# A change to a kernel

A Trainium2 kernel in raw Bass. Each change is traced through the code before it is run; then its result is given, and at the end why.

## The inputs

From the reference program:

~~~python
kernel_name = 'mk_adj_preln_d2_adj_r2_287347'
_drawn_inputs = setup_inputs
def setup_inputs(seed: int=0):
    np.random.seed(seed)
    _w = jnp.asarray
    def _rec_inputs():
        import jax
        import jax.numpy as jnp
        _gk = jax.random.key(seed)
        x = -0.0005207 + 1.001 * jax.random.normal(jax.random.fold_in(_gk, 1), (4096, 128), jnp.float32)
        _w = (1.0 + jnp.arange(4096, dtype=jnp.float32)) ** (-0.5)
        _w = _w / _w.mean()
        _pij = jnp.clip(0.000488281 * _w[:, None] * _w[None, :], 0.0, 1.0)
        _a = jax.random.uniform(jax.random.fold_in(_gk, 2), (4096, 4096)) < _pij
        _af = _a.astype(jnp.float32)
        adj = _af
        return (x, adj)
    x, adj = _rec_inputs()
    def _L0_gnn_setup():
        import jax, jax.numpy as jnp
        import numpy as np
        NEG_INF = -9000000000000000.0
        NEG_SLOPE = 0.2
        key = jax.random.key(seed)
        k1, k2, k3, k4 = jax.random.split(key, 4)
        N, d_in, d_out = (4096, 128, 128)
        x = jax.random.normal(k1, (N, d_in), dtype=jnp.float32)
        adj = jax.random.randint(k2, (N, N), 0, 2).astype(jnp.float32)
        W = jax.random.normal(k3, (d_in, d_out), dtype=jnp.float32) * (1.0 / np.sqrt(d_in))
        a = jax.random.normal(k4, (2 * d_out,), dtype=jnp.float32) * (1.0 / np.sqrt(2 * d_out))
        return {'x': x, 'adj': adj, 'W': W, 'a': a}
    _L0_gnn_all = _L0_gnn_setup()
    _L0_gnn_in = {k: v for k, v in _L0_gnn_all.items() if k in ('W', 'a')}
    del _L0_gnn_all
    def _L1_gnn_setup():
        import jax, jax.numpy as jnp
        import numpy as np
        N = 4096
        D = 128
        CUTOFF = 1.0
        MU = 1.0
        SIGMA = 0.5
        def sensitivity(r, mu, sigma):
            return jnp.exp(-(1.0 / r - 1.0 / mu) ** 2 / (2.0 * sigma * sigma))
        key = jax.random.key(seed)
        k_z, k_d, k_w = jax.random.split(key, 3)
        z = jax.random.normal(k_z, (N, D), dtype=jnp.float32)
        dist_matrix = jax.random.uniform(k_d, (N, N), dtype=jnp.float32) * 2.0 + 0.05
        W = jax.random.normal(k_w, (D, D), dtype=jnp.float32)
        B = jnp.zeros((D,), dtype=jnp.float32)
        return {'z': z, 'dist_matrix': dist_matrix, 'W': W, 'B': B}
    _L1_gnn_all = _L1_gnn_setup()
    _L1_gnn_in = {k: v for k, v in _L1_gnn_all.items() if k in ('W', 'B')}
    del _L1_gnn_all
    return {'x': x, 'adj': adj, 'L0_gnn_W': _L0_gnn_in['W'], 'L0_gnn_a': _L0_gnn_in['a'], 'L1_gnn_W': _L1_gnn_in['W'], 'L1_gnn_B': _L1_gnn_in['B']}
def setup_inputs(seed=0):
    import zlib
    import numpy as np
    out = dict(_drawn_inputs(seed))
    spreads = {'L1_gnn_B': (0.0, 0.1)}
    factors = {}
    for name, (base, spread) in spreads.items():
        noise = np.random.default_rng([zlib.crc32(name.encode()), seed]).standard_normal(out[name].shape)
        drawn = base * np.exp(spread * noise) if base else spread * noise
        out[name] = jnp.asarray(drawn.astype(out[name].dtype))
    for name, factor in factors.items():
        out[name] = (out[name] * factor).astype(out[name].dtype)
    return out
~~~

## The kernel

This version passes the check below. Parts that the changes do not touch are left out, as marked.

~~~python
import concourse.bass as bass
from concourse import mybir
from contextlib import ExitStack
REDUCE_MAX = bass.bass_isa.ReduceOp.max
N, D, P = 4096, 128, 128
NB = N // P
SG = 4
HR = N // SG
KB = HR // P
CC = 4
CW = N // CC
HK = 4
CHUNKS = SG * CC * 2
AR = 6
BW = 512
E1 = D + 1
QA, AA, ONE, WH, SS, DD, TW = 0, 1, 2, 3, 131, 132, 133
XO = 8
BPO = NB // XO
MOMENTS_AHEAD = 3
GB = 4
G0_STEPS = 18
G1_STEPS = 6
RECIPROCAL_MAX = 1.0e18
TINY = 1.0e-30
EPS = 1e-5
SLOPE = 0.2
RANGE = 20.0
MASKED = -3.0e38
BELOW_ONE = 1.0 - 2.0 ** -24
EDGE = 4096.0
TAKEN = -1.0
SKIPPED = 8192.0
GE = 8
RING_GROUPS = 4
LANES = 16
STEPS = SG * CC
def segments(n):
    bounds = {P} | {BW * b for b in range(1, N // BW + 1)}
    low, high = P ** 0.5, N ** 0.5
    for i in range(1, n):
        at = int((low + (high - low) * i / n) ** 2) // 8 * 8
        if all(abs(at - b) >= 16 for b in bounds):
            bounds.add(at)
    bounds = sorted(bounds)
    return [(lo // BW, lo % BW, lo % BW + hi - lo) for lo, hi in zip(bounds, bounds[1:])]
SEGMENTS = [segments(n) for n in (21, 14, 11, 10)]
def chunk(i):
    s = i // (2 * CC)
    first = 1 if s == 0 else s
    return s, (first + i % (2 * CC) // 2) % CC, i % 2
def is_diagonal(i):
    s, c, _ = chunk(i)
    return s == c
def column_step(s):
    return next(n for n in range(CC * s, CC * s + CC) if chunk(2 * n)[1] == 0)
PIECES = [((0, 1, 2, 3), 32), ((4, 5, 6, 7), 24), ((8, 9, 10), 16), ((11,), 8), ((12, 13, 14), 16), ((15,), 8)]
SUPER_OF_PIECE = [steps[0] // CC for steps, _ in PIECES]
GROUPS_OF_PIECE = [slots // GE for _, slots in PIECES]
FIRST_GROUP = [sum(GROUPS_OF_PIECE[:n]) for n in range(len(PIECES))]
GROUPS = sum(GROUPS_OF_PIECE)
PIECE_OF_GROUP = [n for n, g in enumerate(GROUPS_OF_PIECE) for _ in range(g)]
SUPER_OF_GROUP = [SUPER_OF_PIECE[n] for n in PIECE_OF_GROUP]
ROUNDS = GROUPS_OF_PIECE
MAX_SLOTS = max(slots for _, slots in PIECES)
def piece_segments(n):
    s = SUPER_OF_PIECE[n]
    columns = {chunk(2 * step)[1] for step in PIECES[n][0]}
    return [x for x in SEGMENTS[s] if x[0] // 2 in columns]
NCAND = max(len(piece_segments(n)) for n in range(len(PIECES))) * 8
DVE_CHECKED = [0, 1, 2, 4, 6, 10, 11, 14, 18, 20, 23, 25, 27]
ACT_CHECKED = [i for i in range(CHUNKS) if i not in DVE_CHECKED]
CLEARED = 6
CLEANED = [i for i in range(CHUNKS) if is_diagonal(i) and i != CLEARED]
NVC, NAC = len(DVE_CHECKED), len(ACT_CHECKED)
SCAN_AT = {**{2 * n + 2: n for n in range(14)}, 29: 14}
PICK_AT = {8: 0, 16: 1, 22: 2, 24: 3, 29: 4}
PLACE_AT = {8: 0, 16: 1, 22: 2, 25: 3, 29: 4}
DECODE_AT = {9: 0, 17: 1, 23: 2, 26: 3, 30: 4}
HUB_ORDER = [2, 3, 4, 5, 6, 7, 0, 1]
HUB_AT = {6: [0], 7: [1], 9: [2, 3], 10: [4], 11: [5, 6], 12: [7]}
HUB_ROWS_AT = 14
SPREAD_HUB_AT = 16
ROW_SCORES_AT = {9: [(1, 0), (1, 1)], 18: [(2, 0)], 19: [(2, 1)], 23: [(3, 0)], 24: [(3, 1)]}
ROW_WEIGHTS_AT = {10: [(1, 0), (1, 1)], 19: [(2, 0)], 20: [(2, 1)], 24: [(3, 0)], 25: [(3, 1)]}
WEIGH_AT = {13: 0, 15: 1, 17: 2, 19: 3, 21: 4, 23: 5, 26: 6, 28: 7, 30: 8}
SCATTER_AT = {14: 0, 16: 1, 18: 2, 20: 3, 22: 4, 24: 5, 27: 6, 29: 7, 31: 8}
ADD_COLUMNS_AT = {13: 0, 21: 1, 28: 2}
EPILOGUE_AT = {21: 0, 28: 1}
STORE_AT = {23: 0, 30: 1}
def gnn_program(nc, x, adj, w0, a0, w1, b1, out):
    fp32, bf16, fp8, i32, u32 = (mybir.dt.float32, mybir.dt.bfloat16, mybir.dt.float8e4, mybir.dt.int32,
                                 mybir.dt.uint32)
    ALU, ACT, AX = mybir.AluOpType, mybir.ActivationFunctionType, mybir.AxisListType
# ... lines 95 to 97 left out
    out_supers = out.rearrange("(s p k) d -> s p k d", s=SG, p=P, k=KB)
    out_tiles = out.rearrange("(s p k) d -> s k p d", p=P, k=KB)
    table = nc.dram_tensor("node_table", (N, TW), fp32, kind="Internal").ap()
    table_supers = table.rearrange("(s p k) c -> s p k c", s=SG, p=P, k=KB)
    ctx = ExitStack()
    with ctx:
        def sb(name, shape, dt=fp32):
            return ctx.enter_context(nc.sbuf_tensor(name, shape, dt))
        def sem(name):
            return ctx.enter_context(nc.semaphore(name))
        ring = sb("adj_ring", [P, AR, HK * CW])
        x_sb = sb("x_sb", [P, NB, D])
        pool_mem = sb("gathered_rows", [P, RING_GROUPS * GE * TW])
        hT = pool_mem[:, 0:N]
        rows = pool_mem[:, :].rearrange("p (e c) -> p e c", c=TW)
        whe = sb("whe", [P, NB, TW])
# ... lines 114 to 120 left out
        spread = sb("spread", [P, 2, GE * KB, LANES])
        summed = sb("summed", [P, KB, E1])
        outb = sb("outb", [P, KB, D])
# ... lines 124 to 135 left out
        lane_of_p = sb("lane_of_p", [P, LANES])
# ... lines 137 to 152 left out
        w_self = sb("w_self", [P, NB])
# ... lines 154 to 161 left out
        edge_w = sb("edge_w", [P, GE, KB])
        full = sb("full", [P, len(PIECES), 2])
        bad_v = sb("bad_v", [P, NVC])
        signs = sb("signs", [P, NAC])
        sizes = sb("sizes", [P, NAC])
        excess = sb("excess", [P, NAC])
        plain = sb("plain", [P, NAC])
        verdicts = sb("verdicts", [P, 4])
        rden = sb("rden", [P, KB])
        ends = sb("ends", [P, 4])
        ends_all = sb("ends_all", [P, 4])
        neg_dmax = sb("neg_dmax", [P, 1])
        end_max = sb("end_max", [P, 1])
        good = sb("good", [P, 1])
        bad = sb("bad", [P, 1])
        bad_all = sb("bad_all", [P, 1])
        flag = sb("flag", [P, 1], i32)
        s_tile = sb("s_tile", [P, 1])
        top = sb("top", [P, 1])
        top_s = sb("top_s", [P, 1])
        top_l = sb("top_l", [P, 1])
        neg_top = sb("neg_top", [P, 1])
# ... lines 184 to 198 left out
        def hn_block(b):
            return general_mem[:, b % 16 * D:(b % 16 + 1) * D]
        def diagonal_of(i):
            slot = ring[:, i % AR, :]
            return bass.AP(slot.tensor, slot.offset + i % 2 * HK * P, [list(slot.ap[0]), [CW + P, HK], [1, P]])
        bank = [ctx.enter_context(nc.psum_tensor(f"bank{n}", [P, 512], fp32)) for n in range(8)]
        def col_weights(s):
            return hub_w[:, :, :, :].rearrange("p a b i -> p (a b) i") if s == 2 else col_w[:, :, :]
        def word_bank(step, half):
            return bank[2 * (step % 2) + half]
        def acc_of(t):
            return bank[4 + t // 3][:, t % 3 * E1:(t % 3 + 1) * E1]
        w_loaded, a_loaded, hub_whe_loaded = sem("w_loaded"), sem("a_loaded"), sem("hub_whe_loaded")
# ... lines 212 to 232 left out
        picked, removed, full_seen, placed_set, words_done, decode_step, index_set, bits_set, table_stored = (
            sem(n) for n in ("picked", "removed", "full_seen", "placed_set", "words_done", "decode_step", "index_set", "bits_set",
                             "table_stored"))
        gathered = [sem(f"gathered{g}") for g in range(RING_GROUPS)]
        weight_step, spread_set, scattered, acc_read, epilogue_step, finished, stored = (
            sem(n) for n in ("weight_step", "spread_set", "scattered", "acc_read", "epilogue_step", "finished",
                             "stored"))
        verdict_step, bad_reduced, flag_set = sem("verdict_step"), sem("bad_reduced"), sem("flag_set")
        g_w1, g_b1, g_ones, g_loaded, g_diag, g_drow, g_drow_set = (
            sem(n) for n in ("g_w1", "g_b1", "g_ones", "g_loaded", "g_diag", "g_drow", "g_drow_set"))
        g0_vec, g0_exp, g0_tr, g0_ev, g0_mm, g0_std, g0_h2tr, g0_h2T, g0_msg = (
            sem(n) for n in ("g0_vec", "g0_exp", "g0_tr", "g0_ev", "g0_mm", "g0_std", "g0_h2tr",
                             "g0_h2T", "g0_msg"))
        g1_loaded, g1_vec, g1_act, g1_tr, g1_ev, g1_mm, g1_row_free = (
            sem(n) for n in ("g1_loaded", "g1_vec", "g1_act", "g1_tr", "g1_ev", "g1_mm", "g1_row_free"))
        def gathered_upto(g):
            return 16 * GE * (g // RING_GROUPS + 1)
        block = ctx.enter_context(nc.Block())
        @block.sync
        def _(sp):
            sp.dma_start(w0_sb[:, 0:D], w0).then_inc(w_loaded, 16)
            with nc.allow_non_contiguous_dma(reason="256 values"):
                sp.dma_start(a_sb[:, :], a0.rearrange("(c d) -> d c", c=2)).then_inc(a_loaded, 16)
            def load_chunk(i):
                s, c, h = chunk(i)
                sp.dma_start(ring[:, i % AR, :].rearrange("p (k n) -> p k n", k=HK),
                             adj_chunks[s, c, h]).then_inc(adj_ready[i % AR], 16)
            def store(s):
                sp.wait_ge(finished, s + 1)
                sp.dma_start(out_supers[s], outb[:, :, :]).then_inc(stored, 16)
            for o in range(XO):
                sp.dma_start(x_sb[:, o * BPO:(o + 1) * BPO, :], x_octants[o // 2, o % 2]).then_inc(x_loaded[o], 16)
            for i in range(AR):
                load_chunk(i)
            for i in range(AR, CHUNKS):
                old = i - AR
                sp.wait_ge(packed, old + 1)
                if chunk(old)[1] == 0:
                    sp.wait_ge(col_turned, 2 * chunk(old)[0] + chunk(old)[2] + 1)
                if chunk(old)[0] == 0 and chunk(old)[2] == 0:
                    sp.wait_ge(hub_turned, old + 2)
                if old in DVE_CHECKED:
                    sp.wait_ge(checked_v, DVE_CHECKED.index(old) + 1)
                else:
                    sp.wait_ge(checked_a, ACT_CHECKED.index(old) + 1)
                load_chunk(i)
            store(2)
            store(3)
            sp.wait_ge(stored, 16 * SG)
            sp.wait_ge(flag_set, 1)
            general = sp.value_load(flag[0:1, 0:1])
            with sp.If(general != 0):
                sp.dma_start(w1_sb, w1).then_inc(g_w1, 16)
                sp.dma_start(b1_sb, b1.partition_broadcast(P)).then_inc(g_b1, 16)
                def load_row_tile(sup, k):
                    if not (isinstance(sup, int) and sup + k == 0):
                        sp.wait_ge(g0_vec, G0_STEPS * (sup * KB + k - 1) + 1)
                    sp.dma_start(g_adj, adj_tiles[sup, k]).then_inc(g_loaded, 16)
                def store_and_load(sup, k, before):
                    sp.wait_ge(g1_vec, G1_STEPS * (sup * KB + k))
                    sp.dma_start(out_tiles[before], g_out).then_inc(g1_row_free, 16)
                    sp.dma_start(g_adj, adj_tiles[sup, k]).then_inc(g1_loaded, 16)
                for k in range(KB):
                    load_row_tile(0, k)
                with sp.Fori(1, SG) as sup:
                    for k in range(KB):
                        load_row_tile(sup, k)
                sp.nop().then_inc(g1_row_free, 16)
                sp.wait_ge(g0_vec, G0_STEPS * (NB - 1) + 1)
                sp.dma_start(g_adj, adj_tiles[0, 0]).then_inc(g1_loaded, 16)
                for k in range(1, KB):
                    store_and_load(0, k, (0, k - 1))
                with sp.Fori(1, SG) as sup:
                    store_and_load(sup, 0, (sup - 1, KB - 1))
                    for k in range(1, KB):
                        store_and_load(sup, k, (sup, k - 1))
                sp.wait_ge(g1_vec, G1_STEPS * NB)
                sp.dma_start(out_tiles[SG - 1, KB - 1], g_out).then_inc(g1_row_free, 16)
                sp.wait_ge(g1_row_free, 16 * (NB + 1))
        @block.gpsimd
        def _(pool):
            nc.gpsimd.memset(eps_t[:, :], EPS).then_inc(small_set, 1)
            nc.gpsimd.memset(below_one[:, :], BELOW_ONE).then_inc(small_set, 1)
            nc.gpsimd.memset(minus_one[:, :], -1.0).then_inc(small_set, 1)
            pool.wait_ge(ident_set, 1)
            nc.gpsimd.tensor_scalar(offdiag[:, :], ident[:, :], -1.0, 1.0, ALU.mult, ALU.add).then_inc(code_set, 1)
            nc.gpsimd.tensor_copy(ident_bf[:, :], ident[:, :]).then_inc(code_set, 1)
            for k in range(KB):
                nc.gpsimd.tensor_scalar(pack_w[:, k, :], ident[:, :], EDGE * 2 ** k, None, ALU.mult).then_inc(code_set, 1)
            pool.wait_ge(code_set, KB + 2)
            nc.gpsimd.tensor_scalar(codes[0:32, :].rearrange("p (a b) -> p a b", a=16),
                                    iota[0:32, 0:16].rearrange("p (a o) -> p a o", o=1).broadcast_to([32, 16, 32]),
                                    32.0, None, ALU.mult).then_inc(code_set, 1)
            pool.wait_ge(code_set, KB + 3)
            nc.gpsimd.tensor_scalar(codes[32:64, :].rearrange("p (a b) -> p a b", a=16),
                                    iota[32:64, 0:32].rearrange("p (o b) -> p o b", o=1).broadcast_to([32, 16, 32]),
                                    1.0, None, ALU.mult).then_inc(code_set, 1)
            pool.wait_ge(code_set, KB + 4)
            nc.gpsimd.memset(codes[64:128, :], 1.0).then_inc(code_set, 1)
            pool.wait_ge(code_set, KB + 5)
            nc.gpsimd.memset(code_w[0:64, :, :], 1.0 / 32).then_inc(code_set, 1)
            pool.wait_ge(code_set, KB + 6)
            for b in range(N // BW):
                nc.gpsimd.memset(code_w[64:128, b, :], float(BW * b // 64)).then_inc(code_set, 1)
            pool.wait_ge(code_set, KB + 6 + N // BW)
            for k in range(KB):
                nc.gpsimd.memset(bit_mask[:, k:k + 1], 1 << (12 + k)).then_inc(tail_set, 1)
            nc.gpsimd.memset(whe[:, :, ONE], 1.0).then_inc(tail_set, 1)
            nc.gpsimd.memset(pool_mem[:, N:RING_GROUPS * GE * TW], 0.0).then_inc(tail_set, 1)
            pool.wait_ge(ends_step, 4)
            nc.gpsimd.partition_all_reduce(ends_all[:, :], ends[:, :], P,
                                           REDUCE_MAX).then_inc(ends_reduced, 1)
            pool.wait_ge(a_set, 1)
            pool.wait_ge(qa_set, 1)
            pool.wait_ge(tail_set, KB + 2)
            for s in range(SG):
                pool.dma_start(table_supers[s], whe[:, s * KB:(s + 1) * KB, :]).then_inc(table_stored, 16)
            pool.wait_ge(table_stored, 16 * SG)
            pool.dma_start(hub_whe[:, :], table[0:P, :]).then_inc(hub_whe_loaded, 16)
            for g in range(GROUPS):
                n = PIECE_OF_GROUP[g]
                if g == FIRST_GROUP[n]:
                    pool.wait_ge(index_set, n + 1)
                if g < RING_GROUPS:
                    pool.wait_ge(whe_done, 2 * XO)
                else:
                    pool.wait_ge(scattered, g - RING_GROUPS + 1)
                for t in range(GE):
                    at = (g - FIRST_GROUP[n]) * GE + t
                    pool.indirect_dma_start(
                        out=rows[:, g % RING_GROUPS * GE + t, :], out_offset=None, in_=table,
                        in_offset=bass.IndirectOffsetOnAxis(ap=index[:, n % 3, at:at + 1].bitcast(u32), axis=0),
                        bounds_check=N - 1, oob_is_err=False).then_inc(gathered[g % RING_GROUPS], 16)
            pool.wait_ge(verdict_step, 10)
            nc.gpsimd.partition_all_reduce(bad_all[:, :], bad[:, :], P,
                                           REDUCE_MAX).then_inc(bad_reduced, 1)
        @block.tensor
        def _(pe):
            pe.wait_ge(ident_set, 1)
            pe.wait_ge(w_loaded, 16)
            nc.tensor.transpose(bank[7][:, 0:D], w0_sb[:, 0:D], ident[:, :]).then_inc(w0T_done, 1)
            pe.wait_ge(w0T_copied, 1)
            pe.wait_ge(a_loaded, 16)
            nc.tensor.matmul(bank[6][:, 0:2], w0T, a_sb[:, :], start=True, stop=True).then_inc(wa_done, 1)
            def transpose_h(n):
                pe.wait_ge(hn_done, n + 1)
                if n >= 2:
                    pe.wait_ge(hT_copied, n - 1)
                for b in range(4):
                    last = nc.tensor.transpose(bank[4 + n % 2][:, b * P:(b + 1) * P],
                                               hn_block(4 * n + b), ident[:, :])
                last.then_inc(hT_done, 1)
# ... lines 385 to 456 left out
            def lane_scores():
                pe.wait_ge(masks_set, 1)
                pe.wait_ge(s_by_bit_set, 1)
                nc.tensor.matmul(bank[6][:, 0:NB * KB], lane_j, s_by_bit, start=True,
                                 stop=True).then_inc(s_slots_done, 1)
            def row_scores(s, half):
                if s == 0:
                    to = bank[4 + half]
                elif s == 1:
                    pe.wait_ge(col_w_set, 2)
                    to = bank[5 + half]
                else:
                    if half:
                        pe.wait_ge(r_rows_set, 2 * s + 1)
                    else:
                        pe.wait_ge(bits_set, s)
                    to = bank[7]
                for b in range(4):
                    nb = KB * s + 4 * half + b
                    last = nc.tensor.transpose(to[:, b * P:(b + 1) * P], whe[:, nb, SS:SS + 1].broadcast_to([P, P]),
                                               ident[:, :])
                last.then_inc(r_rows_done, 1)
            def hub_group(m):
                pe.wait_ge(hub_w_set, m + 1)
                for b in range(4):
                    last = nc.tensor.matmul(bank[7][:, 0:E1], hub_w[:, m % 2, b, :],
                                            whe[:, 4 * HUB_ORDER[m] + b, ONE:ONE + E1],
                                            start=(m + b == 0), stop=(m + b == XO + 2))
                last.then_inc(hub_added, 1)
            def place(n):
                to = bank[4] if n == 0 else bank[7]
                if n == 0:
                    pe.wait_ge(hub_kept, 2 * CC)
                elif n == 1 or n == 2 or n == 4:
                    pe.wait_ge(col_w_set, 2 * SUPER_OF_PIECE[n] + 2)
                elif n == 3:
                    pe.wait_ge(r_rows_set, 2 * SG)
                else:
                    pe.wait_ge(bits_set, n)
                pe.wait_ge(placed_set, n + 1)
                for g in range(GROUPS_OF_PIECE[n]):
                    last = nc.tensor.matmul(to[:, g * GE:(g + 1) * GE], placed[:, g, :], turn_of_p[:, :],
                                            start=True, stop=True, skip_group_check=True)
                last.then_inc(words_done, 1)
            def add_columns(s):
                pe.wait_ge(col_w_set, 2 * s + 2)
                pe.wait_ge(hub_square_clear, 1)
                pe.wait_ge(hub_whe_loaded, 16)
                if s == 0:
                    pe.wait_ge(r_rows_set, 4)
                    pe.wait_ge(r_slots_set, 1)
                    pe.wait_ge(bits_set, 1)
                else:
                    pe.wait_ge(acc_read, s)
                weights = col_weights(s)
                for t in range(KB):
                    last = nc.tensor.matmul(acc_of(t), weights[:, t, :], hub_whe[:, ONE:ONE + E1], start=(t % 3 == 0),
                                            stop=True, skip_group_check=True)
                last.then_inc(col_added, 1)
            def scatter(g):
                pe.wait_ge(gathered[g % RING_GROUPS], gathered_upto(g))
                pe.wait_ge(spread_set, g + 1)
                for t in range(KB):
                    last = nc.tensor.matmul(acc_of(t), spread[:, g % 2, t * KB:(t + 1) * KB, :],
                                            rows[:, g % RING_GROUPS * GE + t, ONE:ONE + E1], start=False,
                                            stop=True, skip_group_check=True)
                last.then_inc(scattered, 1)
            def spread_hub():
                pe.wait_ge(hub_rows_set, 1)
                where = ident[:, :].rearrange("p (m t) -> p t m", t=KB)
                for t in range(KB):
                    last = nc.tensor.matmul(acc_of(t)[0:P // KB, :], where[:, t, :], hub_rows, start=False,
                                            stop=True, skip_group_check=True)
                last.then_inc(hub_spread, 1)
# ... lines 531 to 556 left out
                    add_columns(ADD_COLUMNS_AT[i])
                if i in SCATTER_AT:
                    scatter(SCATTER_AT[i])
                for s, half in ROW_SCORES_AT.get(i, ()):
                    row_scores(s, half)
            place(len(PIECES) - 1)
            for g in range(len(SCATTER_AT), GROUPS):
                if g == FIRST_GROUP[4]:
                    add_columns(SG - 1)
                scatter(g)
            def general_transposes(tr, ev, t):
                for n in range(8):
                    if n >= 4:
                        pe.wait_ge(ev, t * 8 + n - 3)
                    for b in range(4):
                        jb = 4 * n + b
                        last = nc.tensor.transpose(bank[n % 4][:, b * P:(b + 1) * P],
                                                   g_weight[:, jb * P:(jb + 1) * P], ident[:, :])
                    last.then_inc(tr, 1)
            pe.wait_ge(flag_set, 1)
            general = pe.value_load(flag[0:1, 0:1])
            with pe.If(general != 0):
                pe.wait_ge(g_ones, 1)
                for n in range(8):
                    pe.wait_ge(g_diag, n + 1)
                    if n >= 2:
                        pe.wait_ge(g_drow_set, n - 1)
                    nc.tensor.matmul(bank[n % 2][:, :], ones, g_diag_d, start=True, stop=True).then_inc(g_drow, 1)
                pe.wait_ge(g_drow_set, 8)
                pe.wait_ge(g_w1, 16)
                with pe.Fori(0, NB) as t:
# ... lines 588 to 594 left out
                    pe.wait_ge(g0_vec, G0_STEPS * t + G0_STEPS - 1)
                    nc.tensor.transpose(bank[5][:, 0:P], h2, ident[:, :]).then_inc(g0_h2tr, 1)
                    pe.wait_ge(g0_h2T, t + 1)
                    nc.tensor.matmul(bank[6][:, 0:D], h2T, w1_sb,
                                     start=True, stop=True).then_inc(g0_msg, 1)
                pe.wait_ge(g0_vec, G0_STEPS * NB)
                with pe.Fori(0, NB) as t:
# ... lines 602 to 609 left out
        def _(act):
            act.wait_ge(small_set, 3)
            def deviations(o):
                octant = slice(o * BPO, (o + 1) * BPO)
                act.wait_ge(moments_set, o + 1)
                nc.scalar.activation(std[:, octant], mv[:, octant, 1], ACT.Sqrt,
                                     bias=eps_t[:, :]).then_inc(std_set, 1)
# ... lines 617 to 625 left out
            def rectify(n):
                act.wait_ge(hT_done, n + 1)
                nc.scalar.activation(hT[:, n * 512:(n + 1) * 512], bank[4 + n % 2][:, :],
                                     ACT.Relu).then_inc(hT_copied, 1)
            def copy_projection(n):
                for half in range(2):
                    act.wait_ge(whe_done, 2 * n + half + 1)
                    nb = 4 * n + 2 * half
                    nc.scalar.activation(whe[:, nb:nb + 2, WH:TW],
                                         bank[6 + half][:, 0:2 * (D + 2)].rearrange("p (b n) -> p b n", b=2),
                                         ACT.Copy).then_inc(whe_copied, 1)
            def keep_hub(i):
                c = chunk(i)[1]
                for half in range(2):
                    act.wait_ge(hub_turned, i + half + 1)
                    nc.scalar.activation(hub_mask[:, KB * c + 4 * half:KB * c + 4 * half + 4, :],
                                         bank[4 + half][:, :].rearrange("p (b i) -> p b i", b=4),
                                         ACT.Copy, saturate=False).then_inc(hub_kept, 1)
            def check(i):
                n = ACT_CHECKED.index(i)
# ... lines 646 to 662 left out
            def store(s):
                act.wait_ge(finished, s + 1)
                act.dma_start(out_supers[s], outb[:, :, :]).then_inc(stored, 16)
# ... lines 666 to 700 left out
            def general_copies(tr, ev, t):
                for n in range(8):
                    act.wait_ge(tr, t * 8 + n + 1)
                    nc.scalar.activation(g_wT[:, n * 512:(n + 1) * 512], bank[n % 4][:, :],
                                         ACT.Copy).then_inc(ev, 1)
# ... lines 706 to 729 left out
        def _(dve):
            def mask(ins, n):
                ins.then_inc(mask_step, 1)
                dve.wait_ge(mask_step, n)
# ... lines 734 to 756 left out
            def moments(o):
                blocks = range(o * BPO, (o + 1) * BPO)
                dve.wait_ge(x_loaded[o], 16)
                for b in blocks:
                    last = nc.vector.bn_stats(stats[:, b, :], x_sb[:, b, :])
                last.then_inc(stats_set, 1)
                dve.wait_ge(stats_set, o + 1)
                for b in blocks:
                    last = nc.vector.bn_aggr(mv[:, b, :], stats[:, b, :])
                last.then_inc(moments_set, 1)
            def deviation_inverse(o):
                octant = slice(o * BPO, (o + 1) * BPO)
                dve.wait_ge(std_set, o + 1)
                nc.vector.reciprocal(rstd[:, octant], std[:, octant]).then_inc(rstd_set, 1)
                dve.wait_ge(rstd_set, o + 1)
                nc.vector.scalar_tensor_tensor(shift[:, octant], mv[:, octant, 0], -1.0, rstd[:, octant], ALU.mult,
                                               ALU.mult).then_inc(shift_set, 1)
# ... lines 774 to 784 left out
            def clear_diagonal(i):
                dve.wait_ge(checked_v, DVE_CHECKED.index(i) + 1)
                dve.wait_ge(code_set, 1)
                own = diagonal_of(i)
                nc.vector.tensor_tensor(own, own, offdiag[:, :].rearrange("p (o n) -> p o n", o=1).broadcast_to([P, HK, P]),
                                        ALU.mult).then_inc(diag_cleared, 1)
            def clean_diagonal(i):
                dve.wait_ge(adj_ready[i % AR], (i // AR + 1) * 16)
                dve.wait_ge(code_set, 1)
                if i >= 8:
                    dve.wait_ge(packed, i - 7 if i % 2 == 0 else i - 7)
                nc.vector.tensor_tensor(clean[:, i % 2, :, :], diagonal_of(i),
                                        offdiag[:, :].rearrange("p (o n) -> p o n", o=1).broadcast_to([P, HK, P]),
                                        ALU.mult).then_inc(diag_clean, 1)
            def scan(step):
                s, c, _ = chunk(2 * step)
                n = next(m for m, (steps, _) in enumerate(PIECES) if step in steps)
                mine = piece_segments(n)
                dve.wait_ge(packed, 2 * step + 2)
                if step == PIECES[n][0][0] and n:
                    dve.wait_ge(picked, sum(ROUNDS[:n]))
                for half in range(2):
                    for at, (b, lo, hi) in enumerate(mine):
                        if b == 2 * c + half:
                            last = nc.vector.max(cand[:, at * 8:(at + 1) * 8], word_bank(step, half)[:, lo:hi])
                    last.then_inc(scanned, 1)
            def pick(n):
                last_step = PIECES[n][0][-1]
                w = len(piece_segments(n)) * 8
                dve.wait_ge(scanned, 2 * last_step + 2)
                if n:
                    dve.wait_ge(placed_set, n)
                    dve.wait_ge(full_seen, n)
                nc.vector.tensor_reduce(full[:, n, 0:1], cand[:, 0:w].rearrange("p (g e) -> p g e", e=8)[:, :, 7],
                                        AX.X, ALU.max)
                for r in range(ROUNDS[n]):
                    best = slots[:, 8 * r:8 * r + 8]
                    if r:
                        dve.wait_ge(removed, sum(ROUNDS[:n]) - n + r)
                    nc.vector.max(best, cand[:, 0:w]).then_inc(picked, 1)
                    dve.wait_ge(picked, sum(ROUNDS[:n]) + r + 1)
                    if r + 1 < ROUNDS[n]:
                        nc.vector.match_replace(cand[:, 0:w], best, cand[:, 0:w], TAKEN).then_inc(removed, 1)
                end = 8 * ROUNDS[n]
                if n:
                    dve.wait_ge(words_done, n)
                gs = GROUPS_OF_PIECE[n]
                nc.vector.tensor_tensor(
                    placed[:, 0:gs, :].rearrange("p g (l j) -> p g l j", j=GE),
                    slots[:, 0:end].rearrange("p (g o j) -> p g o j", o=1, j=GE).broadcast_to([P, gs, LANES, GE]),
                    lane_of_p[:, :].rearrange("p (o l q) -> p o l q", o=1, q=1).broadcast_to([P, gs, LANES, GE]),
                    ALU.mult).then_inc(placed_set, 1)
                nc.vector.tensor_scalar(full[:, n, 1:2], slots[:, end - 1:end], 1.0, None, ALU.mult).then_inc(full_seen, 1)
            def decode(n):
                w = 8 * ROUNDS[n]
                source = bank[4] if n == 0 else bank[7]
                if n == 0:
                    dve.wait_ge(tail_set, KB)
                dve.wait_ge(words_done, n + 1)
                if n:
                    dve.wait_ge(index_set, n)
                    dve.wait_ge(bits_set, n)
                nc.vector.tensor_copy(words_i[:, 0:w], source[:, 0:w]).then_inc(decode_step, 1)
                nc.vector.tensor_scalar(empty_i[:, 0:w], source[:, 0:w], EDGE, SKIPPED, ALU.is_lt,
                                        ALU.mult).then_inc(decode_step, 1)
                dve.wait_ge(decode_step, 3 * n + 2)
                if n >= 3:
                    for g in range(FIRST_GROUP[n - 3], FIRST_GROUP[n - 2]):
                        dve.wait_ge(gathered[g % RING_GROUPS], gathered_upto(g))
                nc.vector.scalar_tensor_tensor(index[:, n % 3, 0:w], words_i[:, 0:w], 4095, empty_i[:, 0:w],
                                               ALU.bitwise_and, ALU.bitwise_or).then_inc(index_set, 1)
                if n >= 3:
                    dve.wait_ge(weight_step, 3 * FIRST_GROUP[n - 2])
                nc.vector.tensor_tensor(
                    bits_i[:, n % 3, 0:w, :], words_i[:, 0:w].rearrange("p (e o) -> p e o", o=1).broadcast_to([P, w, KB]),
                    bit_mask[:, :].rearrange("p (o k) -> p o k", o=1).broadcast_to([P, w, KB]),
                    ALU.bitwise_and).then_inc(decode_step, 1)
                dve.wait_ge(decode_step, 3 * n + 3)
                nc.vector.tensor_scalar(bits[:, n % 3, 0:w, :], bits_i[:, n % 3, 0:w, :], 0.0, None,
                                        ALU.is_gt).then_inc(bits_set, 1)
            def weigh(g):
                n, s = PIECE_OF_GROUP[g], SUPER_OF_GROUP[g]
                at = g % RING_GROUPS * GE
                mine = slice((g - FIRST_GROUP[n]) * GE, (g - FIRST_GROUP[n] + 1) * GE)
                if g == 0:
                    dve.wait_ge(r_slots_set, 1)
                dve.wait_ge(bits_set, n + 1)
                dve.wait_ge(gathered[g % RING_GROUPS], gathered_upto(g))
                if g >= 1:
                    dve.wait_ge(spread_set, g)
                nc.vector.tensor_tensor(edge_w[:, :, :], r_slots[:, s * KB:(s + 1) * KB, :],
                                        rows[:, at:at + GE, QA:QA + 1].broadcast_to([P, GE, KB]),
                                        ALU.mult).then_inc(weight_step, 1)
                dve.wait_ge(weight_step, 3 * g + 1)
                nc.vector.tensor_tensor(edge_w[:, :, :], edge_w[:, :, :],
                                        rows[:, at:at + GE, AA:AA + 1].broadcast_to([P, GE, KB]),
                                        ALU.max).then_inc(weight_step, 1)
                dve.wait_ge(weight_step, 3 * g + 2)
                nc.vector.tensor_tensor(edge_w[:, :, :], edge_w[:, :, :], bits[:, n % 3, mine, :],
                                        ALU.mult).then_inc(weight_step, 1)
                dve.wait_ge(weight_step, 3 * g + 3)
                if g >= 2:
                    dve.wait_ge(scattered, g - 1)
                nc.vector.tensor_tensor(
                    spread[:, g % 2, :, :],
                    edge_w[:, :, :].rearrange("p e (k o) -> p (e k) o", o=1).broadcast_to([P, GE * KB, LANES]),
                    lane_of_p[:, :].rearrange("p (o l) -> p o l", o=1).broadcast_to([P, GE * KB, LANES]),
                    ALU.mult).then_inc(spread_set, 1)
            def hub(m):
                n = HUB_ORDER[m]
                if m == 0:
                    dve.wait_ge(r_hub_set, 1)
                    dve.wait_ge(qa_set, 1)
                    dve.wait_ge(a_set, 1)
                dve.wait_ge(hub_kept, 2 * (next(i for i in range(0, 2 * CC, 2) if chunk(i)[1] == n // 2) // 2) + n % 2 + 1)
                if m >= 2:
                    dve.wait_ge(hub_added, m - 1)
                for b in range(4):
                    nb = 4 * n + b
                    last = nc.vector.tensor_scalar(hub_w[:, m % 2, b, :], r_hub[:, :], whe[:, nb, QA:QA + 1],
                                                   whe[:, nb, AA:AA + 1], ALU.mult, ALU.max)
                last.then_inc(hub_scaled, 1)
                dve.wait_ge(hub_scaled, m + 1)
                nc.vector.tensor_tensor(hub_w[:, m % 2, :, :], hub_w[:, m % 2, :, :], hub_mask[:, 4 * n:4 * n + 4, :],
                                        ALU.mult).then_inc(hub_w_set, 1)
            def column(i):
# ... lines 911 to 930 left out
                nc.vector.tensor_tensor(half[:, :, first:HK, :], half[:, :, first:HK, :], turned[:, :, first:HK, :],
                                        ALU.mult).then_inc(col_w_set, 1)
            def epilogue(s):
                dve.wait_ge(scattered, max(g for g in range(GROUPS) if SUPER_OF_GROUP[g] == s) + 1)
                if s == 0:
                    dve.wait_ge(hub_spread, 1)
                dve.wait_ge(checked_v, sum(1 for i in DVE_CHECKED if i <= ([at for at, n in EPILOGUE_AT.items() if n == s] + [CHUNKS])[0]))
                for t in range(KB):
                    nb = s * KB + t
                    last = nc.vector.scalar_tensor_tensor(summed[:, t, :], whe[:, nb, ONE:ONE + E1], w_self[:, nb:nb + 1],
                                                          acc_of(t), ALU.mult, ALU.add)
                last.then_inc(acc_read, 1)
                dve.wait_ge(acc_read, s + 1)
                nc.vector.reciprocal(rden[:, :], summed[:, :, 0]).then_inc(epilogue_step, 1)
                dve.wait_ge(epilogue_step, s + 1)
                if s >= 1:
                    dve.wait_ge(stored, 16 * s)
                for t in range(KB):
                    last = nc.vector.scalar_tensor_tensor(outb[:, t, :], summed[:, t, 1:E1], rden[:, t:t + 1],
                                                          x_sb[:, s * KB + t, :], ALU.mult, ALU.add)
                last.then_inc(finished, 1)
            def judge():
                def verdict(ins, n):
                    ins.then_inc(verdict_step, 1)
                    dve.wait_ge(verdict_step, n)
                dve.wait_ge(checked_a, NAC)
                dve.wait_ge(checked_v, NVC)
                dve.wait_ge(full_seen, len(PIECES))
                verdict(nc.vector.scalar_tensor_tensor(excess[:, :], sizes[:, :], 2.0, signs[:, :],
                                                       ALU.mult, ALU.add), 1)
                verdict(nc.vector.tensor_scalar(plain[:, :], excess[:, :], float(HK * CW), None, ALU.is_equal), 2)
                verdict(nc.vector.tensor_reduce(verdicts[:, 0:1], plain[:, :], AX.X, ALU.min), 3)
                verdict(nc.vector.tensor_reduce(verdicts[:, 1:2], bad_v[:, :], AX.X, ALU.max), 4)
                verdict(nc.vector.tensor_reduce(verdicts[:, 2:3], full[:, :, :].rearrange("p s n -> p (s n)"), AX.X, ALU.max), 5)
                verdict(nc.vector.tensor_scalar(verdicts[:, 1:2], verdicts[:, 1:2], 0.0, verdicts[:, 0:1],
                                                ALU.is_le, ALU.mult), 6)
                verdict(nc.vector.tensor_scalar(verdicts[:, 2:3], verdicts[:, 2:3], EDGE, verdicts[:, 1:2],
                                                ALU.is_lt, ALU.mult), 7)
                dve.wait_ge(end_max_set, 1)
                verdict(nc.vector.tensor_scalar(good[:, :], end_max[:, :], RANGE, verdicts[:, 2:3],
                                                ALU.is_le, ALU.mult), 8)
                verdict(nc.vector.tensor_scalar(bad[:, :], good[:, :], -1.0, 1.0, ALU.mult, ALU.add), 9)
                nc.vector.tensor_copy(verdicts[:, 3:4], bad[:, :]).then_inc(verdict_step, 1)
                dve.wait_ge(bad_reduced, 1)
                nc.vector.tensor_copy(flag[:, :], bad_all[:, :]).then_inc(flag_set, 1)
            moments(0)
            dve.wait_ge(w0T_done, 1)
            nc.vector.tensor_copy(w0T, bank[7][:, 0:D]).then_inc(w0T_copied, 1)
            moments(1)
            dve.wait_ge(wa_done, 1)
            nc.vector.tensor_copy(w0_sb[:, D:D + 2], bank[6][:, 0:2]).then_inc(wa_copied, 1)
# ... lines 982 to 989 left out
            for n, (col, op, neg) in enumerate(((DD, ALU.max, False), (DD, ALU.min, True),
                                                (SS, ALU.max, False), (SS, ALU.min, True))):
                nc.vector.tensor_reduce(ends[:, n:n + 1], whe[:, :, col], AX.X, op, negate=neg).then_inc(ends_step, 1)
            nc.vector.tensor_tensor(sd_sum[:, :], whe[:, :, SS], whe[:, :, DD], ALU.add).then_inc(sd_set, 1)
            nc.vector.tensor_tensor(s_by_bit.rearrange("p (n k) -> p n k", k=KB),
                                    whe[:, :, SS:SS + 1].broadcast_to([P, NB, KB]),
# ... lines 996 to 1000 left out
            for i in range(2, CHUNKS):
# ... lines 1002 to 1007 left out
                if i == 5:
# ... lines 1009 to 1014 left out
                    nc.vector.tensor_copy(r_hub[:, :].rearrange("p (l t) -> p l t", t=KB),
                                          r_rows[:, :, 0:LANES].rearrange("p t l -> p l t")).then_inc(r_hub_set, 1)
                    dve.wait_ge(self_set, 1)
                if i in DECODE_AT:
# ... lines 1019 to 1028 left out
                    weigh(WEIGH_AT[i])
                if i in EPILOGUE_AT:
                    epilogue(EPILOGUE_AT[i])
            scan(STEPS - 1)
            pick(len(PIECES) - 1)
            decode(len(PIECES) - 1)
            for g in range(len(WEIGH_AT), GROUPS):
                weigh(g)
                if g + 1 < GROUPS and SUPER_OF_GROUP[g + 1] != SUPER_OF_GROUP[g]:
                    epilogue(SUPER_OF_GROUP[g])
            epilogue(SG - 1)
            judge()
            dve.wait_ge(flag_set, 1)
            general = dve.value_load(flag[0:1, 0:1])
            with dve.If(general != 0):
                nc.vector.memset(ones, 1.0).then_inc(g_ones, 1)
                for n in range(8):
                    if n >= 1:
# ... lines 1047 to 1053 left out
                with dve.Fori(0, NB) as t:
                    def step(ins, n):
                        ins.then_inc(g0_vec, 1)
                        dve.wait_ge(g0_vec, G0_STEPS * t + n)
# ... lines 1058 to 1077 left out
                    step(nc.vector.bn_stats(stats[:, 0, :], x1_tile), 13)
                    nc.vector.tensor_scalar(x_sb[:, bass.ds(t, 1), :], x1_tile, 1.0, None, ALU.mult).then_inc(g0_vec, 1)
                    step(nc.vector.bn_aggr(mv[:, 0, :], stats[:, 0, :]), 15)
                    dve.wait_ge(g0_std, t + 1)
# ... lines 1082 to 1087 left out
                    def step(ins, n):
                        ins.then_inc(g1_vec, 1)
                        dve.wait_ge(g1_vec, G1_STEPS * t + n)
# ... lines 1091 to 1109 left out
_INS = ["x", "adj", "L0_gnn_W", "L0_gnn_a", "L1_gnn_W", "L1_gnn_B"]
def kernel(**inputs):
# ... lines 1112 to 1116 left out
    for name in _INS:
        a = np.ascontiguousarray(inputs[name])
        arrays[f"in_{name}"] = a
        args.append(nc.dram_tensor(f"in_{name}", a.shape, mybir.dt.from_np(a.dtype), kind="ExternalInput").ap())
    args.append(nc.dram_tensor("out_0", (N, D), mybir.dt.float32, kind="ExternalOutput").ap())
# ... lines 1122 to 1124 left out
~~~

## The check

Each version is built for the chip and then run in the instruction-level simulator with its race detector on. The run must end, and the outputs must be finite and agree with the reference within bounds. A version can fail by a data race, a semaphore race, a deadlock, NaN or inf, wrong values, a read of memory that it has not written, or a refusal by the build. The simulator fills memory that was never written with NaN and refuses most reads of bytes that still belong to an earlier tile.

## Change 1, to the kernel above

~~~diff
--- before.py
+++ after.py
@@ -35,6 +35,7 @@
 RING_GROUPS = 4
 LANES = 16
 STEPS = SG * CC
+STORES = SG + 1
 def segments(n):
     bounds = {P} | {BW * b for b in range(1, N // BW + 1)}
     low, high = P ** 0.5, N ** 0.5
@@ -166,7 +167,7 @@
         sizes = sb("sizes", [P, NAC])
         excess = sb("excess", [P, NAC])
         plain = sb("plain", [P, NAC])
-        verdicts = sb("verdicts", [P, 4])
+        verdicts = sb("verdicts", [P, 3])
         rden = sb("rden", [P, KB])
         ends = sb("ends", [P, 4])
         ends_all = sb("ends_all", [P, 4])
@@ -174,7 +175,6 @@
         end_max = sb("end_max", [P, 1])
         good = sb("good", [P, 1])
         bad = sb("bad", [P, 1])
-        bad_all = sb("bad_all", [P, 1])
         flag = sb("flag", [P, 1], i32)
         s_tile = sb("s_tile", [P, 1])
         top = sb("top", [P, 1])
@@ -237,6 +237,8 @@
         weight_step, spread_set, scattered, acc_read, epilogue_step, finished, stored = (
             sem(n) for n in ("weight_step", "spread_set", "scattered", "acc_read", "epilogue_step", "finished",
                              "stored"))
+        half_spread, half_scattered, half_read, half_finished = (
+            sem(n) for n in ("half_spread", "half_scattered", "half_read", "half_finished"))
         verdict_step, bad_reduced, flag_set = sem("verdict_step"), sem("bad_reduced"), sem("flag_set")
         g_w1, g_b1, g_ones, g_loaded, g_diag, g_drow, g_drow_set = (
             sem(n) for n in ("g_w1", "g_b1", "g_ones", "g_loaded", "g_diag", "g_drow", "g_drow_set"))
@@ -277,11 +279,14 @@
                     sp.wait_ge(checked_a, ACT_CHECKED.index(old) + 1)
                 load_chunk(i)
             store(2)
-            store(3)
-            sp.wait_ge(stored, 16 * SG)
+            for h in range(2):
+                sp.wait_ge(half_finished, h + 1)
+                sp.dma_start(out_supers[SG - 1][:, h * HK:(h + 1) * HK, :],
+                             outb[:, h * HK:(h + 1) * HK, :]).then_inc(stored, 16)
             sp.wait_ge(flag_set, 1)
             general = sp.value_load(flag[0:1, 0:1])
             with sp.If(general != 0):
+                sp.wait_ge(stored, 16 * STORES)
                 sp.dma_start(w1_sb, w1).then_inc(g_w1, 16)
                 sp.dma_start(b1_sb, b1.partition_broadcast(P)).then_inc(g_b1, 16)
                 def load_row_tile(sup, k):
@@ -309,6 +314,7 @@
                 sp.wait_ge(g1_vec, G1_STEPS * NB)
                 sp.dma_start(out_tiles[SG - 1, KB - 1], g_out).then_inc(g1_row_free, 16)
                 sp.wait_ge(g1_row_free, 16 * (NB + 1))
+            sp.wait_ge(stored, 16 * STORES)
         @block.gpsimd
         def _(pool):
             nc.gpsimd.memset(eps_t[:, :], EPS).then_inc(small_set, 1)
@@ -363,9 +369,6 @@
                         out=rows[:, g % RING_GROUPS * GE + t, :], out_offset=None, in_=table,
                         in_offset=bass.IndirectOffsetOnAxis(ap=index[:, n % 3, at:at + 1].bitcast(u32), axis=0),
                         bounds_check=N - 1, oob_is_err=False).then_inc(gathered[g % RING_GROUPS], 16)
-            pool.wait_ge(verdict_step, 10)
-            nc.gpsimd.partition_all_reduce(bad_all[:, :], bad[:, :], P,
-                                           REDUCE_MAX).then_inc(bad_reduced, 1)
         @block.tensor
         def _(pe):
             pe.wait_ge(ident_set, 1)
@@ -521,6 +524,21 @@
                                             rows[:, g % RING_GROUPS * GE + t, ONE:ONE + E1], start=False,
                                             stop=True, skip_group_check=True)
                 last.then_inc(scattered, 1)
+            def count_bad():
+                pe.wait_ge(verdict_step, 9)
+                pe.wait_ge(index_set, len(PIECES))
+                nc.tensor.matmul(bank[7][0:1, 0:1], whe[:, 0, ONE:ONE + 1], bad[:, :], start=True,
+                                 stop=True).then_inc(bad_reduced, 1)
+            def scatter_last():
+                g = GROUPS - 1
+                pe.wait_ge(gathered[g % RING_GROUPS], gathered_upto(g))
+                for h in range(2):
+                    pe.wait_ge(half_spread, h + 1)
+                    for t in range(h * HK, (h + 1) * HK):
+                        last = nc.tensor.matmul(acc_of(t), spread[:, g % 2, t * KB:(t + 1) * KB, :],
+                                                rows[:, g % RING_GROUPS * GE + t, ONE:ONE + E1], start=False,
+                                                stop=True, skip_group_check=True)
+                    last.then_inc(half_scattered, 1)
             def spread_hub():
                 pe.wait_ge(hub_rows_set, 1)
                 where = ident[:, :].rearrange("p (m t) -> p t m", t=KB)
@@ -560,10 +578,12 @@
                 for s, half in ROW_SCORES_AT.get(i, ()):
                     row_scores(s, half)
             place(len(PIECES) - 1)
-            for g in range(len(SCATTER_AT), GROUPS):
+            count_bad()
+            for g in range(len(SCATTER_AT), GROUPS - 1):
                 if g == FIRST_GROUP[4]:
                     add_columns(SG - 1)
                 scatter(g)
+            scatter_last()
             def general_transposes(tr, ev, t):
                 for n in range(8):
                     if n >= 4:
@@ -885,11 +905,17 @@
                 dve.wait_ge(weight_step, 3 * g + 3)
                 if g >= 2:
                     dve.wait_ge(scattered, g - 1)
-                nc.vector.tensor_tensor(
-                    spread[:, g % 2, :, :],
-                    edge_w[:, :, :].rearrange("p e (k o) -> p (e k) o", o=1).broadcast_to([P, GE * KB, LANES]),
-                    lane_of_p[:, :].rearrange("p (o l) -> p o l", o=1).broadcast_to([P, GE * KB, LANES]),
-                    ALU.mult).then_inc(spread_set, 1)
+                if g < GROUPS - 1:
+                    spread_of(g, 0, GE).then_inc(spread_set, 1)
+                else:
+                    for h in range(2):
+                        spread_of(g, h * HK, (h + 1) * HK).then_inc(half_spread, 1)
+            def spread_of(g, lo, hi):
+                return nc.vector.tensor_tensor(
+                    spread[:, g % 2, lo * KB:hi * KB, :],
+                    edge_w[:, lo:hi, :].rearrange("p e (k o) -> p (e k) o", o=1).broadcast_to([P, (hi - lo) * KB, LANES]),
+                    lane_of_p[:, :].rearrange("p (o l) -> p o l", o=1).broadcast_to([P, (hi - lo) * KB, LANES]),
+                    ALU.mult)
             def hub(m):
                 n = HUB_ORDER[m]
                 if m == 0:
@@ -949,6 +975,26 @@
                     last = nc.vector.scalar_tensor_tensor(outb[:, t, :], summed[:, t, 1:E1], rden[:, t:t + 1],
                                                           x_sb[:, s * KB + t, :], ALU.mult, ALU.add)
                 last.then_inc(finished, 1)
+            def last_epilogue():
+                s = SG - 1
+                dve.wait_ge(scattered, GROUPS - 1)
+                dve.wait_ge(stored, 16 * s)
+                for h in range(2):
+                    mine = range(h * HK, (h + 1) * HK)
+                    dve.wait_ge(half_scattered, h + 1)
+                    for t in mine:
+                        nb = s * KB + t
+                        last = nc.vector.scalar_tensor_tensor(summed[:, t, :], whe[:, nb, ONE:ONE + E1],
+                                                              w_self[:, nb:nb + 1], acc_of(t), ALU.mult, ALU.add)
+                    last.then_inc(half_read, 1)
+                    dve.wait_ge(half_read, h + 1)
+                    dve.wait_ge(epilogue_step, s + h)
+                    nc.vector.reciprocal(rden[:, h * HK:(h + 1) * HK], summed[:, h * HK:(h + 1) * HK, 0]).then_inc(epilogue_step, 1)
+                    dve.wait_ge(epilogue_step, s + h + 1)
+                    for t in mine:
+                        last = nc.vector.scalar_tensor_tensor(outb[:, t, :], summed[:, t, 1:E1], rden[:, t:t + 1],
+                                                              x_sb[:, s * KB + t, :], ALU.mult, ALU.add)
+                    last.then_inc(half_finished, 1)
             def judge():
                 def verdict(ins, n):
                     ins.then_inc(verdict_step, 1)
@@ -970,9 +1016,8 @@
                 verdict(nc.vector.tensor_scalar(good[:, :], end_max[:, :], RANGE, verdicts[:, 2:3],
                                                 ALU.is_le, ALU.mult), 8)
                 verdict(nc.vector.tensor_scalar(bad[:, :], good[:, :], -1.0, 1.0, ALU.mult, ALU.add), 9)
-                nc.vector.tensor_copy(verdicts[:, 3:4], bad[:, :]).then_inc(verdict_step, 1)
                 dve.wait_ge(bad_reduced, 1)
-                nc.vector.tensor_copy(flag[:, :], bad_all[:, :]).then_inc(flag_set, 1)
+                nc.vector.tensor_copy(flag[0:1, :], bank[7][0:1, 0:1]).then_inc(flag_set, 1)
             moments(0)
             dve.wait_ge(w0T_done, 1)
             nc.vector.tensor_copy(w0T, bank[7][:, 0:D]).then_inc(w0T_copied, 1)
@@ -1032,12 +1077,12 @@
             scan(STEPS - 1)
             pick(len(PIECES) - 1)
             decode(len(PIECES) - 1)
+            judge()
             for g in range(len(WEIGH_AT), GROUPS):
                 weigh(g)
                 if g + 1 < GROUPS and SUPER_OF_GROUP[g + 1] != SUPER_OF_GROUP[g]:
                     epilogue(SUPER_OF_GROUP[g])
-            epilogue(SG - 1)
-            judge()
+            last_epilogue()
             dve.wait_ge(flag_set, 1)
             general = dve.value_load(flag[0:1, 0:1])
             with dve.If(general != 0):
~~~

### Trace

1. The diff in order.
 - `STORES = SG + 1` = 5.
 - `verdicts` shrinks to three columns and `bad_all` goes.
 - Four semaphores are added: `half_spread`, `half_scattered`, `half_read`, `half_finished`.
 - SP stores the last super in two halves and waits for `16 * STORES` inside the If and after it.
 - Pool loses its final all-reduce.
 - PE gains `count_bad` (bank 7) and `scatter_last` (banks 4 to 6).
 - `weigh` splits the last spread through `spread_of`.
 - DVE gains `last_epilogue`; `judge` moves ahead of the last weighing and reads its flag from bank 7.

2. Constants. `GROUPS_OF_PIECE` = 4, 3, 2, 1, 2, 1, so `GROUPS` = 13 and `FIRST_GROUP` = 0, 4, 7, 9, 10, 12. `SUPER_OF_PIECE` = 0, 1, 2, 2, 3, 3. KB = 8, HK = 4, GE = 8. The halves are therefore t = 0..3 and t = 4..7.

3. Store counts. Supers 0, 1 and 2 give 48, and two halves add 32, reaching 80 = `16 * STORES`. Could 48 be met by a mixture? The first half is issued only after `half_finished` 1, which follows `dve.wait_ge(stored, 16 * s)` with s = 3. At that wait only the first three stores exist. The two halves share the semaphore in flight, but their only wait is for the full 80. That count holds. The halves of `outb` are disjoint, so DVE writing half 1 does not touch half 0 under its store.

4. Can the early `judge` hang? It waits for `checked_a` NAC, `checked_v` NVC and `full_seen` 6. The last DVE-checked chunk is 27, inside the loop, and pick(5) precedes. ACT's store(1) needs `finished` 2, given by epilogue(1) at i = 28. The body of `check` is left out, as is the producer of `end_max_set`; no printed line makes either depend on a later weighing. `judge` then waits for `bad_reduced`. On PE, `count_bad` follows place(5), which needs `placed_set` 6 and `bits_set` 5, both before `judge`. Scatter 8 needs weigh(8), at i = 30. No cycle is seen.

5. Does `count_bad` damage bank 7? Its write starts a group at `bank[7][0:1, 0:1]`. The preceding readers are the two decode(5) instructions reading `source`. `pe.wait_ge(index_set, len(PIECES))` needs 6, and decode raises `index_set` only after `decode_step` 3n+2 = 17, covering both reads. `acc_of` stops at bank 4 + 7 // 3 = 6. Bank 7 is free here.

6. Operands of `count_bad`: stationary `whe[:, 0, ONE:ONE + 1]` is [128,1], moving `bad` is [128,1], and the output is [1,1] fp32 in PSUM. The ones were memset by Pool; PE has waited for `hub_whe_loaded`, which follows Pool's `tail_set` KB + 2 wait. `bad` is covered by `verdict_step` 9, the last increment now. The sum is the number of bad partitions, zero exactly when the old maximum is zero. DVE copies it after `bad_reduced`, and the shown loads use only `flag[0:1, 0:1]`. Legal and initialised.

7. Last spread. For g = 12 the buffer is 0. `scattered` 11 means scatter(10), its previous reader, is finished. Slices lo*KB:hi*KB are 0:32 and 32:64 of the (e k) axis, matching `t*KB:(t+1)*KB` in the matmuls. `spread_set` reaches 12 from groups 0..11, which weigh(12) waits for. The gather count is 16*8*4 = 512 on `gathered[0]`. `scattered` ends at 12 = `GROUPS - 1`, exactly what `last_epilogue` awaits. Pool's largest wait is 9 for g = 12. The values are right.

8. DVE temporaries. `epilogue_step` is 3 after three epilogues; the half waits are 3, 4, then 4, 5. `summed` and `rden` from epilogue(2) are safe because `stored` 48 implies `finished` 3. `half_read` 1 and 2 guard each reciprocal. Closed by those counts.

9. PSUM during the halves. Which banks does each half use?
 - `acc_of(t)` is `bank[4 + t // 3]`.
 - Half 0: t = 0, 1, 2 in bank 4 and t = 3 in bank 5, columns 0:129.
 - Half 1: t = 4, 5 in bank 5, columns 129:387; t = 6, 7 in bank 6.
 - Bank 5 belongs to both halves.

10. Is the sharing ordered? PE raises `half_scattered` to 1 on the t = 3 matmul, then waits only `pe.wait_ge(half_spread, h + 1)` = 2. DVE raises `half_spread` to 2 inside weigh(12), before `last_epilogue` starts. On DVE, `half_scattered` 1 releases reads of `acc_of(0)` to `acc_of(3)`. Does PE await `half_read` anywhere? No: that semaphore is awaited only by DVE. The DVE read of `acc_of(3)` in bank 5 and the PE writes of `acc_of(4)` and `acc_of(5)` in bank 5 therefore have no order, on all 128 partitions.

11. Do disjoint columns excuse it? The Trainium skill's PSUM page states that a TensorE write and a VectorE read in one bank and quadrant at once raise a collision even at disjoint columns, and asks for guards by bank and quadrant. The old epilogue waited until all eight tiles were scattered, and the next `add_columns` waited for `acc_read`; the split loses that separation for bank 5.

12. Would timing keep them apart? After `half_scattered` 1, DVE first reads three tiles in bank 4, while PE's first two matmuls go to bank 5. The accesses may narrowly miss in one simulated timing, but no wait makes them miss. A detector that only compares overlapping times could let it through.

13. Remaining places. SP's general branch still waits for all 80 before writing `out`, and DVE and PE reach their flag loads after their last-half work. Four more semaphores cannot be totalled from the printed lines. No second fault appears.

14. Weighing: values, counts and liveness hold. The one fault is the unguarded sharing of bank 5 between `acc_of(3)` being read and `acc_of(4)`, `acc_of(5)` being written. The forecast is a data race in the form of a PSUM bank conflict, with doubt only over whether the detector judges by order or by actual overlap.

Verdict before the run: it fails with a data race (chance of passing: 33 in 100).

### Result

The version failed with a data race.

~~~text
PsumBankConflict: PSUM bank conflict (core 0): DVE READ(bank5) and the earlier PE WRITE(bank5) both use PSUM bank 5, partitions 0-31, and nothing orders them: the earlier instruction is PE instruction #672 and engine DVE is only synchronized with PE instructions through #670.
Prior Instruction I-1709 :  PE Matmult out=[dt.float32@bank5_set+258:[[512, 128], [1, 129]]] in=[dt.float32@gathered_rows_set+667:[[4256, 128], [1, 129]], dt.float32@spread_set+640:[[2048, 128], [1, 128]]] start_tensor_calc=False stop_tensor_calc=True tile_size=(128, 128) tile_position=(0, 0) 
Current Instruction I-3164 : DVE TensorScalarPtr out=[dt.float32@summed_set+387:[[1032, 128], [1, 129]]] in=[dt.float32@whe_set+3593:[[4256, 128], [1, 129]], dt.float32@w_self_set+27:[[32, 128], [1, 1]], dt.float32@bank5_set:[[512, 128], [1, 129]]] op0=AluOpType.mult reverse0=False op1=AluOpType.add reverse1=False apply_transpose=False is_tensor_scalar_addr=False is_scalar_tensor_tensor=True is_tensor_tensor_scan=False negate_second_output=False  update:S[half_read]++1
~~~

## Trying a fix

Steps 9 and 10 found it. PE #672 writes `bank5_set+258`, which is `acc_of(5)`; the DVE instruction reads `bank5_set` into `summed_set+387`, which is `acc_of(3)`. DVE's synchronization through #670 is `half_scattered` 1. A repair can make PE wait for `half_read` 1 before half 1.

~~~diff
--- before.py
+++ after.py
@@ -535,4 +535,6 @@
                 for h in range(2):
                     pe.wait_ge(half_spread, h + 1)
+                    if h:
+                        pe.wait_ge(half_read, h)
                     for t in range(h * HK, (h + 1) * HK):
                         last = nc.tensor.matmul(acc_of(t), spread[:, g % 2, t * KB:(t + 1) * KB, :],
~~~

PE now starts t = 4 only after `half_read` 1, raised by the DVE read of `acc_of(3)`; DVE reads half 1 only after `half_scattered` 2. Bank 5 is ordered both ways. No cycle arises: `half_read` 1 needs only `half_scattered` 1, `scattered` 12 and `stored` 48, none of which half 1 produces. The two store halves and the early verdict stay. A later fault, such as one at the final stores, could still have been hidden. Chance of passing: 88 in 100.

The patched version passed the check.

The run confirms that `pe.wait_ge(half_read, h)` cures the conflict and ends; it was not run on a chip. PE's half 1 matmuls no longer overlap DVE's half 0 reads, those into bank 6 included. "`half_read` 1 needs only" is too narrow: DVE first passes `bad_reduced` in `judge`, which half 1 does not produce either. Of the general branch only the waits named in step 13 were traced, and the left-out lines were not traced.

## Why change 1 failed

The deciding rule, in the message and in the Trainium skill's PSUM page, is that two engines must be ordered per bank and quadrant, even at disjoint columns. In the original `epilogue`, the wait on `scattered` covered all eight tiles before any was read, so no write of the same group was left to meet a read. On a chip an actual overlap raises a collision and spoils the read; DVE reads three bank 4 tiles first, so whether the accesses would meet is open.

The trace in hindsight. The forecast was right, and steps 9 to 11 decide the case.

The waits recount: `gathered_upto(12)` = 512, `scattered` 11 before the last spread, `epilogue_step` 3, 4, then 4, 5, and 80 for the five stores.

The doubt in steps 12 and 14 is settled: the message objects that "nothing orders them", so this checker goes by order and not by timed overlap. Step 4 rested partly on the left-out body of `check` and the unseen producer of `end_max_set`; the patched version keeps the early `judge` and ends, which settles that doubt for the simulator.

To carry over. When an accumulator read-out is split into parts so that VectorE reads one while TensorE still writes the next, map every tile to its PSUM bank and 32-partition quadrants, and check that no bank and quadrant lies in two parts unless a wait orders the two engines. Disjoint columns do not help.
